# A change to a kernel

A Trainium2 kernel in raw Bass. Each change is traced through the code before it is run; then its result is given, and at the end why.

## The inputs

The reference program's inputs, by name, type and shape:

~~~text
x: float32 [128, 64, 384]
adj: float32 [128, 64, 64]
L0_gnn_W_left: float32 [2, 384, 384]
L0_gnn_W_right: float32 [2, 384, 384]
L0_gnn_W_lin: float32 [2, 384, 384]
L0_gnn_b_lin: float32 [2, 384]
L0_gnn_ln_a: float32 [2, 384]
L0_gnn_ln_b: float32 [2, 384]
L1_gnn_Wl: float32 [2, 384, 384]
L1_gnn_bl: float32 [2, 384]
L1_gnn_Ws: float32 [2, 384, 384]
L1_gnn_bs: float32 [2, 384]
L1_gnn_Wr: float32 [2, 384, 384]
L1_gnn_br: float32 [2, 384]
L1_gnn_ln_w: float32 [2, 384]
L1_gnn_ln_b: float32 [2, 384]
~~~

## The kernel

This version passes the check below. Parts that the changes do not touch are left out, as marked.

~~~python
from contextlib import ExitStack
import numpy as np
import concourse.bass as bass
from concourse import mybir
ALU = mybir.AluOpType
ACT = mybir.ActivationFunctionType
AX = mybir.AxisListType
F32 = mybir.dt.float32
F32R = mybir.dt.float32r
BF16 = mybir.dt.bfloat16
P = 128
NT = 4
TOK = NT * P
STREAMS = 2
UNITS = 4
BIG = 1e30
C_EYE, C_LE, C_GT, C_LT, C_SEL, C_ROWS, C_COLS = 0, 128, 256, 384, 512, 1024, 1152
C_ALL = 1664
def constants_table():
    c = np.zeros((P, C_ALL), np.float32)
    j, i = np.arange(P)[:, None], np.arange(P)[None, :]
    c[:, C_EYE:C_EYE + P] = i == j
# ... lines 23 to 30 left out
    c[0, C_COLS:C_COLS + TOK] = np.tile(-BIG * second, NT)
    c[1, C_COLS:C_COLS + TOK] = np.tile(-BIG * (1 - second), NT)
    return c
def nth(i, unit, per, k):
    return i * (UNITS * per) + (unit * per + k + 1)
def wait(eng, sem, value):
    if isinstance(value, int) and value <= 0:
        return
    eng.wait_ge(sem, value)
class Common:
    def __init__(self, H):
        self.H = H
        self.KO = H // P
        self.HC = H + 2
def three_products(H_hi, H_lo, W_hi, W_lo):
    return ((H_hi, W_hi), (H_hi, W_lo), (H_lo, W_hi))
def gated_layers(nc, cm, x, adj, adj_t, w_left, w_right, w_lin_t, b_lin, ln_a, ln_b, table, x1):
    H, KO, HC = cm.H, cm.KO, cm.HC
    LAYERS = w_left.shape[0]
    B = x.shape[0]
    PASSES = B * x.shape[1] // (TOK * STREAMS)
    SCALE = float(H) ** -0.5
    EPS = 1e-3
    QB, VB = 2 * KO, NT
    WN = QB + 2 * NT
    RING = 4
# ... lines 57 to 61 left out
    with ExitStack() as ctx:
        def sb(name, shape, dt=F32):
            return ctx.enter_context(nc.sbuf_tensor("g_" + name, shape, dt))
        def sem(name):
            return ctx.enter_context(nc.semaphore("g_" + name))
# ... lines 67 to 79 left out
        x_res = [sb(f"x_res{s}", [P, NT, H]) for s in range(STREAMS)]
        z = [sb(f"z{s}", [P, NT, HC]) for s in range(STREAMS)]
        ht_hi = [sb(f"ht_hi{s}", [P, KO, TOK], F32R) for s in range(STREAMS)]
        ht_lo = [sb(f"ht_lo{s}", [P, KO, TOK], F32R) for s in range(STREAMS)]
# ... lines 84 to 105 left out
        work = [ctx.enter_context(nc.psum_tensor(f"g_work{n}", [P, 512], F32)) for n in range(RING)]
        turn = [ctx.enter_context(nc.psum_tensor(f"g_turn{n}", [P, 512], F32)) for n in range(2)]
        score_ps = ctx.enter_context(nc.psum_tensor("g_score_ps", [P, NT, 2, P], F32))
        eye = const[:, C_EYE:C_EYE + P]
        q_hi = qv_hi[:].rearrange("p (m t d i) -> p m t d i", m=KO, t=NT, d=2)
        q_lo = qv_lo[:].rearrange("p (m t d i) -> p m t d i", m=KO, t=NT, d=2)
        v_hi = qv_hi[:, 0:NT * HC].rearrange("p (t h) -> p t h", t=NT)
        v_lo = qv_lo[:, 0:NT * HC].rearrange("p (t h) -> p t h", t=NT)
        const_in, bias_in = sem("const_in"), sem("bias_in")
        stage_in = [sem(f"stage_in{n}") for n in range(2)]
# ... lines 116 to 119 left out
        adj_loaded = [sem(f"adj_loaded{s}") for s in range(STREAMS)]
        stored = [sem(f"stored{s}") for s in range(STREAMS)]
        cleared, powers_set = sem("cleared"), sem("powers_set")
        keep_ready = [sem(f"keep_ready{s}") for s in range(STREAMS)]
        turned, turn_read, ht_ready = sem("turned"), sem("turn_read"), sem("ht_ready")
        work_full, work_free = sem("work_full"), sem("work_free")
        q_hi_ready, score_full, masked, score_ready = sem("q_hi_ready"), sem("score_full"), sem("masked"), sem("score_ready")
        exp_ready, prob_ready, prob_hi_ready, prob_lo_ready = sem("exp_ready"), sem("prob_ready"), sem("prob_hi_ready"), sem("prob_lo_ready")
        v_hi_ready, v_lo_ready, ones_set = sem("v_hi_ready"), sem("v_lo_ready"), sem("ones_set")
# ... lines 129 to 135 left out
        def _(sp):
            def load_x(i, s):
                sp.dma_start(x_in[s][:], x_v[i, s]).then_inc(x_loaded[s], 16)
            def load_adj(i, s):
                for b in range(2):
                    h = slice(b * 64, b * 64 + 64)
                    sp.dma_start(a_tr[s][h, :, h], adj_t_v[i, s, b]).then_inc(adj_loaded[s], 16)
                    sp.dma_start(a_nat[s][h, :, h], adj_v[i, s, b]).then_inc(adj_loaded[s], 16)
            sp.dma_start(const[:], table[:, 0:C_SEL]).then_inc(const_in, 16)
            load_x(0, 0)
            weights = [w for l in range(LAYERS) for w in (w_left[l], w_right[l], w_lin_t[l])]
            for n, w in enumerate(weights):
                if n >= 2:
                    sp.wait_ge(stage_split, n - 1)
                sp.dma_start(stage[n % 2][:], w.rearrange("(k p) o -> p k o", p=P)).then_inc(stage_in[n % 2], 16)
                if n == 1:
                    sp.wait_ge(cleared, 4)
                    load_adj(0, 0)
                    sp.dma_start(bias[:], b_lin.partition_broadcast(P)).then_inc(bias_in, 16)
                    sp.dma_start(gain_f[:], ln_a[0].rearrange("(k p) -> p k", p=P),
                                 allow_slow_non_contiguous=True).then_inc(bias_in, 16)
                    sp.dma_start(shift_f[:], ln_b[0].rearrange("(k p) -> p k", p=P),
                                 allow_slow_non_contiguous=True).then_inc(bias_in, 16)
                    sp.dma_start(gain[:], ln_a[1].partition_broadcast(P)).then_inc(bias_in, 16)
                    sp.dma_start(shift[:], ln_b[1].partition_broadcast(P)).then_inc(bias_in, 16)
                    load_x(0, 1)
                    load_adj(0, 1)
            def one_pass(i, last):
                for s in range(STREAMS):
                    sp.wait_ge(x_loaded[s], 16 * (i + 1))
                    wait(sp, summed, i * (STREAMS * NT) + (s + 1 - STREAMS) * NT)
                    sp.dma_start(x_res[s][:], x_in[s][:]).then_inc(x_copied[s], 16)
                    if not last:
                        sp.wait_ge(turned, nth(i, s, KO, KO - 1))
                        sp.wait_ge(x_copied[s], 16 * (i + 1))
                        load_x(i + 1, s)
                for s in range(STREAMS):
                    if not last:
                        sp.wait_ge(prob_ready, nth(i, 2 + s, 1, 0))
                        load_adj(i + 1, s)
                    sp.wait_ge(x1_ready, i * (STREAMS * NT) + NT * (s + 1))
                    sp.dma_start(x1_v[i, s], z[s][:, :, 0:H]).then_inc(stored[s], 16)
            one_pass(0, False)
            with sp.Fori(1, PASSES - 1) as i:
                one_pass(i, False)
            one_pass(PASSES - 1, True)
            for s in range(STREAMS):
                sp.wait_ge(stored[s], 16 * PASSES)
        @block.tensor
        def _(pe):
            def turn_tokens(i, unit):
                layer, s = divmod(unit % UNITS, STREAMS)
                src = x_in[s] if layer == 0 else z[s]
                if layer == 0:
                    pe.wait_ge(x_loaded[s], i * 16 + 16 * (unit // UNITS + 1))
                else:
                    pe.wait_ge(z_ready, i * (STREAMS * NT) + NT * (s + 1))
                for k in range(KO):
                    wait(pe, turn_read, nth(i, unit, KO, k - 2))
                    bank = turn[(unit * KO + k) % 2]
                    for t in range(NT):
                        mm = pe.transpose(bank[:, t * P:(t + 1) * P], src[:, t, k * P:(k + 1) * P], eye)
                    mm.then_inc(turned, 1)
            def work_bank(i, unit, j):
                wait(pe, work_free, nth(i, unit, WN, j - RING))
                return work[(unit * WN + j) % RING]
            def queries(i, unit):
                layer, s = divmod(unit % UNITS, STREAMS)
                pe.wait_ge(ht_ready, nth(i, unit, KO, KO - 1))
                for d in range(2):
                    pe.wait_ge(stage_split, 3 * layer + d + 1)
                    for m in range(KO):
                        bank = work_bank(i, unit, d * KO + m)
                        pairs = [(w[:, layer, d, k, m * P:(m + 1) * P], h[s][:, k, :])
                                 for k in range(KO) for w, h in three_products(wq_hi, wq_lo, ht_hi, ht_lo)]
                        for n, (w, h) in enumerate(pairs):
                            mm = pe.matmul(bank[:], w, h, start=(n == 0), stop=(n == len(pairs) - 1))
                        mm.then_inc(work_full, 1)
            def scores(i, unit):
                s = unit % STREAMS
                pe.wait_ge(work_free, nth(i, unit, WN, QB - 1))
                wait(pe, score_ready, nth(i, unit, 1, -1))
                for t in range(NT):
                    pairs = [(h[s][:, m, t * P:(t + 1) * P], q[:, m, t, :, :])
# ... lines 220 to 233 left out
            def contexts(i, unit):
                pe.wait_ge(prob_lo_ready, nth(i, unit, 1, 0))
                pe.wait_ge(ones_set, nth(i, unit, 1, 0))
                for t in range(NT):
                    pe.wait_ge(v_lo_ready, nth(i, unit, NT, t))
                    bank = work_bank(i, unit, QB + VB + t)
                    for n, (p, v) in enumerate(three_products(prob_hi, prob_lo, v_hi, v_lo)):
                        mm = pe.matmul(bank[:, 0:HC], p[:, t, :], v[:, t, :], start=(n == 0), stop=(n == 2))
                    mm.then_inc(work_full, 1)
            def one_pass(i, last):
                for unit in range(UNITS):
                    more = not (last and unit == UNITS - 1)
                    if more:
                        turn_tokens(i, unit + 1)
                    values(i, unit)
                    contexts(i, unit)
                    if more:
                        queries(i, unit + 1)
                        scores(i, unit + 1)
# ... lines 253 to 255 left out
            scores(0, 0)
            with pe.Fori(0, PASSES - 1) as i:
                one_pass(i, False)
            one_pass(PASSES - 1, True)
        @block.scalar
        def _(act):
            def turn_out(i, unit, k):
                layer, s = divmod(unit % UNITS, STREAMS)
                act.wait_ge(turned, nth(i, unit, KO, k))
                wait(act, ht_ready, nth(i, unit, KO, k - KO))
                bank = turn[(unit * KO + k) % 2]
                for out in (ht_full[:, k, :], ht_hi[s][:, k, :]):
                    if layer == 0:
                        op = nc.scalar.activation(out, bank[:], ACT.Copy)
                    else:
                        op = nc.scalar.activation(out, bank[:], ACT.Relu, bias=shift_f[:, k:k + 1],
                                                  scale=gain_f[:, k:k + 1])
                op.then_inc(turn_read, 1)
            def queries_hi(i, unit):
                for j in range(QB):
                    d, m = divmod(j, KO)
                    act.wait_ge(work_full, nth(i, unit, WN, j))
                    nc.scalar.activation(q_hi[:, m, :, d, :], work[(unit * WN + j) % RING][:], ACT.Copy)\
                        .then_inc(q_hi_ready, 1)
            def exponentials(i, unit):
                act.wait_ge(score_ready, nth(i, unit, 1, 0))
                nc.scalar.activation(prob[:], score_l[:], ACT.Exp, scale=SCALE).then_inc(exp_ready, 1)
            def probabilities_hi(i, unit):
                act.wait_ge(prob_ready, nth(i, unit, 1, 0))
                nc.scalar.activation(prob_hi[:], prob[:], ACT.Copy).then_inc(prob_hi_ready, 1)
            def values_hi(i, unit):
                for t in range(NT):
                    act.wait_ge(work_free, nth(i, unit, WN, QB + t))
                    nc.scalar.activation(v_hi[:, t, 0:H], v_full[:, t, :], ACT.Copy).then_inc(v_hi_ready, 1)
            def contexts_out(i, unit):
                layer, s = divmod(unit, STREAMS)
                if layer == 0:
                    wait(act, stored[s], i * 16)
                for t in range(NT):
                    j = QB + VB + t
                    act.wait_ge(work_full, nth(i, unit, WN, j))
                    nc.scalar.activation(z[s][:, t, :], work[(unit * WN + j) % RING][:, 0:HC], ACT.Copy)\
                        .then_inc(ctx_ready, 1)
            def one_pass(i, last):
                for unit in range(UNITS):
                    more = not (last and unit == UNITS - 1)
                    if more:
                        turn_out(i, unit + 1, 0)
                    exponentials(i, unit)
                    if more:
                        turn_out(i, unit + 1, 1)
                    probabilities_hi(i, unit)
                    if more:
                        turn_out(i, unit + 1, 2)
                    values_hi(i, unit)
                    contexts_out(i, unit)
                    if more:
                        queries_hi(i, unit + 1)
            for k in range(KO):
                turn_out(0, 0, k)
            queries_hi(0, 0)
            act.wait_ge(bias_in, 16 * 5)
            with act.Fori(0, PASSES - 1) as i:
                one_pass(i, False)
            one_pass(PASSES - 1, True)
        @block.gpsimd
        def _(pool):
            def keep_masks(i, s):
                pool.wait_ge(adj_loaded[s], 64 * (i + 1))
                wait(pool, score_ready, nth(i, s, 1, -2))
                tri = [const[:, c:c + P].unsqueeze(1).to_broadcast([P, NT, P]) for c in (C_LE, C_GT)]
                nc.gpsimd.tensor_tensor(keep_l[s][:], a_tr[s][:], tri[0], ALU.mult)
                nc.gpsimd.tensor_tensor(a_nat[s][:], a_nat[s][:], tri[1], ALU.mult).then_inc(keep_ready[s], 1)
            def values_lo(i, unit):
                for t in range(NT):
                    pool.wait_ge(v_hi_ready, nth(i, unit, NT, t))
                    nc.gpsimd.tensor_tensor(v_lo[:, t, 0:H], v_full[:, t, :], v_hi[:, t, 0:H].bitcast(F32),
                                            ALU.subtract).then_inc(v_lo_ready, 1)
                    if t == 0:
                        nc.gpsimd.memset(v_hi[:, :, H:HC].bitcast(F32), 1.0)
                        nc.gpsimd.memset(v_lo[:, :, H:HC].bitcast(F32), 0.0).then_inc(ones_set, 1)
            def roots(i, unit):
                pool.wait_ge(var_ready, nth(i, unit, 1, 0))
                nc.gpsimd.tensor_tensor(sigma[:], var[:], powers[:, 0, :], ALU.pow).then_inc(sigma_ready, 1)
                if unit >= STREAMS:
                    pool.wait_ge(fvar_ready, i * STREAMS + unit - 1)
                    nc.gpsimd.tensor_tensor(frstd[:], fvar[:], powers[:, 1, :], ALU.pow).then_inc(frstd_ready, 1)
            def one_pass(i, last):
                for unit in range(UNITS):
                    values_lo(i, unit)
                    if unit == 0:
                        keep_masks(i, 1)
                    if unit == UNITS - 1 and not last:
                        keep_masks(i + 1, 0)
                    roots(i, unit)
            for s in range(STREAMS):
                nc.gpsimd.memset(a_tr[s][:], 0.0).then_inc(cleared, 1)
                nc.gpsimd.memset(a_nat[s][:], 0.0).then_inc(cleared, 1)
            nc.gpsimd.memset(powers[:, 0, :], 0.5)
            nc.gpsimd.memset(powers[:, 1, :], -0.5).then_inc(powers_set, 1)
            pool.wait_ge(powers_set, 1)
            pool.wait_ge(const_in, 16)
            keep_masks(0, 0)
            with pool.Fori(0, PASSES - 1) as i:
                one_pass(i, False)
            one_pass(PASSES - 1, True)
        @block.vector
        def _(dve):
            def split_weight(n):
                layer, which = divmod(n, 3)
                hi, lo = ((wq_hi[:, layer, which], wq_lo[:, layer, which]) if which < 2
                          else (wv_hi[:, layer], wv_lo[:, layer]))
                dve.wait_ge(stage_in[n % 2], 16 * (n // 2 + 1))
                nc.vector.tensor_copy(hi, stage[n % 2][:]).then_inc(stage_half, 1)
                dve.wait_ge(stage_half, n + 1)
                nc.vector.tensor_tensor(lo, stage[n % 2][:], hi.bitcast(F32), ALU.subtract)\
                    .then_inc(stage_split, 1)
            def turn_lo(i, unit, k):
                s = unit % STREAMS
                dve.wait_ge(turn_read, nth(i, unit, KO, k))
                nc.vector.tensor_tensor(ht_lo[s][:, k, :], ht_full[:, k, :], ht_hi[s][:, k, :].bitcast(F32),
                                        ALU.subtract).then_inc(ht_ready, 1)
            def query_lo(i, unit, j):
                d, m = divmod(j, KO)
                dve.wait_ge(q_hi_ready, nth(i, unit, QB, j))
                bank = work[(unit * WN + j) % RING][:].rearrange("p (t i) -> p t i", t=NT)
                nc.vector.tensor_tensor(q_lo[:, m, :, d, :], bank, q_hi[:, m, :, d, :].bitcast(F32),
                                        ALU.subtract).then_inc(work_free, 1)
            def mask_scores(i, unit):
# ... lines 385 to 390 left out
                dve.wait_ge(masked, nth(i, unit, 1, 0))
                nc.vector.tensor_tensor(score_l[:], score_l[:], score_r[:], ALU.add).then_inc(score_ready, 1)
            def probabilities(i, unit):
                s = unit % STREAMS
                dve.wait_ge(exp_ready, nth(i, unit, 1, 0))
                nc.vector.tensor_tensor(prob[:], prob[:], a_tr[s][:], ALU.mult).then_inc(prob_ready, 1)
            def probabilities_lo(i, unit):
                dve.wait_ge(prob_hi_ready, nth(i, unit, 1, 0))
                nc.vector.tensor_tensor(prob_lo[:], prob[:], prob_hi[:].bitcast(F32), ALU.subtract)\
                    .then_inc(prob_lo_ready, 1)
            def biased_values(i, unit):
                layer = unit // STREAMS
                for t in range(NT):
                    j = QB + t
                    dve.wait_ge(work_full, nth(i, unit, WN, j))
                    nc.vector.tensor_tensor(v_full[:, t, :], work[(unit * WN + j) % RING][:, 0:H],
                                            bias[:, layer, :], ALU.add).then_inc(work_free, 1)
            def context_stats(i, unit):
                for t in range(NT):
                    dve.wait_ge(ctx_ready, nth(i, unit, NT, t))
                    nc.vector.bn_stats(stats[:, t, :], work[(unit * WN + QB + VB + t) % RING][:, 0:H])\
                        .then_inc(work_free, 1)
# ... lines 413 to 431 left out
            def centre(i, s):
                for t in range(NT):
                    nc.vector.scalar_tensor_tensor(z[s][:, t, 0:H], z[s][:, t, 0:H], mv[:, t, 0:1], gain[:],
                                                   ALU.subtract, ALU.mult).then_inc(centred, 1)
            def scale_shift(i, s):
                for t in range(NT):
                    dve.wait_ge(centred, i * (STREAMS * NT) + s * NT + t + 1)
                    nc.vector.scalar_tensor_tensor(z[s][:, t, 0:H], z[s][:, t, 0:H], rstd[:, t:t + 1], shift[:],
                                                   ALU.mult, ALU.add).then_inc(scaled, 1)
            def add_residual(i, s):
                dve.wait_ge(x_copied[s], 16 * (i + 1))
                for t in range(NT):
                    dve.wait_ge(scaled, i * (STREAMS * NT) + s * NT + t + 1)
                    nc.vector.scalar_tensor_tensor(z[s][:, t, 0:H], z[s][:, t, 0:H], 0.0, x_res[s][:, t, :],
                                                   ALU.max, ALU.add).then_inc(summed, 1)
            def final_stats(i, s):
                for t in range(NT):
                    dve.wait_ge(summed, i * (STREAMS * NT) + s * NT + t + 1)
                    nc.vector.bn_stats(fstats[:, t, :], z[s][:, t, 0:H]).then_inc(fstats_ready, 1)
            def final_var(i, s):
                dve.wait_ge(fstats_ready, i * (STREAMS * NT) + (s + 1) * NT)
                nc.vector.memset(fvar[:], 1e-5)
                for t in range(NT):
                    op = nc.vector.bn_aggr(fmv[:, t, :], fstats[:, t, :])
                op.then_inc(fmean_ready, 1)
                dve.wait_ge(fmean_ready, i * STREAMS + s + 1)
                nc.vector.tensor_tensor(fvar[:], fvar[:], fmv[:, :, 1], ALU.add).then_inc(fvar_ready, 1)
            def final_scale(i, s):
                dve.wait_ge(frstd_ready, i * STREAMS + s + 1)
                for t in range(NT):
                    nc.vector.tensor_scalar(z[s][:, t, 0:H], z[s][:, t, 0:H], fmv[:, t, 0:1], frstd[:, t:t + 1],
                                            ALU.subtract, ALU.mult).then_inc(x1_ready, 1)
            def one_pass(i, last):
                for unit in range(UNITS):
                    more = not (last and unit == UNITS - 1)
                    layer, s = divmod(unit, STREAMS)
                    mask_scores(i, unit)
                    if more:
                        turn_lo(i, unit + 1, 0)
                    probabilities(i, unit)
                    if more:
                        turn_lo(i, unit + 1, 1)
                    probabilities_lo(i, unit)
                    if more:
                        turn_lo(i, unit + 1, 2)
                    biased_values(i, unit)
                    context_stats(i, unit)
                    normalise(i, unit)
                    steps = [centre, scale_shift, add_residual, final_stats, final_var, final_scale]
                    for j in range(QB):
                        if more:
                            query_lo(i, unit + 1, j)
                        if layer == 1:
                            steps[j](i, s)
# ... lines 486 to 494 left out
            for n in range(3, 6):
                split_weight(n)
            with dve.Fori(0, PASSES - 1) as i:
                one_pass(i, False)
            one_pass(PASSES - 1, True)
def softmax_layers(nc, cm, x1, adj_t, w_nbr_t, b_nbr, ln_w, ln_b, table, out):
    H, KO, HC = cm.H, cm.KO, cm.HC
    LAYERS = w_nbr_t[0].shape[0]
    PASSES = x1.shape[0] // (TOK * STREAMS)
    SCALE = float(H) ** -0.5
    SIDES = 3
    VB = NT * SIDES
    WN = VB + NT
    RING = 4
    VF = 4
    EARLY = 2
# ... lines 511 to 514 left out
    with ExitStack() as ctx:
        def sb(name, shape, dt=F32):
            return ctx.enter_context(nc.sbuf_tensor("s_" + name, shape, dt))
        def sem(name):
            return ctx.enter_context(nc.semaphore("s_" + name))
# ... lines 520 to 539 left out
        ht_full = sb("ht_full", [P, KO, TOK])
        v_hi = sb("v_hi", [P, NT, 2, HC], F32R)
        v_lo = sb("v_lo", [P, NT, 2, HC], F32R)
        v_full = sb("v_full", [P, VF, H])
        v_own = sb("v_own", [P, NT, H])
# ... lines 545 to 553 left out
        near = sb("near", [P, NT])
        total = sb("total", [P, NT])
        var = sb("var", [P, NT])
        rstd = sb("rstd", [P, NT])
# ... lines 558 to 560 left out
        work = [ctx.enter_context(nc.psum_tensor(f"s_work{n}", [P, 512], F32)) for n in range(RING)]
        turn = [ctx.enter_context(nc.psum_tensor(f"s_turn{n}", [P, 512], F32)) for n in range(2)]
        score_ps = ctx.enter_context(nc.psum_tensor("s_score_ps", [P, NT, P], F32))
        small_ps = ctx.enter_context(nc.psum_tensor("s_small_ps", [P, 512], F32))
        sum_ps = small_ps[:, P:P + NT]
        eye = const[:, C_EYE:C_EYE + P]
        def over_tiles(c):
            return const[:, c:c + P].unsqueeze(1).to_broadcast([P, NT, P])
# ... lines 569 to 573 left out
        adj_loaded = [sem(f"adj_loaded{s}") for s in range(STREAMS)]
        stored = [sem(f"stored{s}") for s in range(STREAMS)]
        cleared, power_set, ones_set, rows_cast = sem("cleared"), sem("power_set"), sem("ones_set"), sem("rows_cast")
        turned, turn_read, ht_ready = sem("turned"), sem("turn_read"), sem("ht_ready")
# ... lines 578 to 581 left out
        diag_ready, own_ready = sem("diag_ready"), sem("own_ready")
        v_hi_ready, v_lo_ready, ctx_ready, near_ready = sem("v_hi_ready"), sem("v_lo_ready"), sem("ctx_ready"), sem("near_ready")
        stats_ready, mean_ready, total_ready, var_ready, rstd_ready, z_ready = (
            sem("stats_ready"), sem("mean_ready"), sem("total_ready"), sem("var_ready"), sem("rstd_ready"), sem("z_ready"))
# ... lines 586 to 588 left out
        def value_job(j):
            return divmod(j, SIDES)
        def freed(i, unit, j):
            return nth(i, unit, WN, j) + RING
# ... lines 593 to 595 left out
        def _(sp):
            def load_x(i, s):
                sp.dma_start(x_in[s][:], x_v[i, s]).then_inc(x_loaded[s], 16)
            def load_adj(i, s):
                for b in range(2):
                    h = slice(b * 64, b * 64 + 64)
                    sp.dma_start(a_tr[s][h, :, h], adj_t_v[i, s, b]).then_inc(adj_loaded[s], 16)
            sp.dma_start(const[:], table[:, 0:C_SEL]).then_inc(const_in, 16)
            load_x(0, 0)
            sp.dma_start(rows_f[:], table[0:NT, C_SEL:C_ALL]).then_inc(const_in, 16)
            weights = [w_nbr_t[n][l] for l in range(LAYERS) for n in range(SIDES)]
            for n, w in enumerate(weights):
                if n >= 2:
                    sp.wait_ge(stage_split, n - 1)
                sp.dma_start(stage[n % 2], w.rearrange("(k p) o -> p k o", p=P)).then_inc(stage_in[n % 2], 16)
                if n == 1:
                    sp.wait_ge(cleared, 2)
                    load_adj(0, 0)
                    for m in range(SIDES):
                        sp.dma_start(bias[:, m], b_nbr[m].partition_broadcast(P)).then_inc(bias_in, 16)
                    sp.dma_start(gain_f[:], ln_w[0].rearrange("(k p) -> p k", p=P),
                                 allow_slow_non_contiguous=True).then_inc(bias_in, 16)
                    sp.dma_start(shift_f[:], ln_b[0].rearrange("(k p) -> p k", p=P),
                                 allow_slow_non_contiguous=True).then_inc(bias_in, 16)
                    sp.dma_start(gain[:], ln_w[1].partition_broadcast(P)).then_inc(bias_in, 16)
                    sp.dma_start(shift[:], ln_b[1].partition_broadcast(P)).then_inc(bias_in, 16)
                    load_x(0, 1)
                    load_adj(0, 1)
            def one_pass(i, last):
                for s in range(STREAMS):
                    sp.wait_ge(x_loaded[s], 16 * (i + 1))
                    wait(sp, summed, i * (STREAMS * NT) + (s + 1 - STREAMS) * NT)
                    sp.dma_start(x_res[s][:], x_in[s][:]).then_inc(x_copied[s], 16)
                    if not last:
                        sp.wait_ge(turned, nth(i, s, KO, KO - 1))
                        sp.wait_ge(x_copied[s], 16 * (i + 1))
                        load_x(i + 1, s)
                for s in range(STREAMS):
                    if not last:
                        sp.wait_ge(own_ready, nth(i, 2 + s, 1, 0))
                        load_adj(i + 1, s)
                    sp.wait_ge(out_ready, i * (STREAMS * NT) + NT * (s + 1))
                    sp.dma_start(out_v[i, s], z[s][:]).then_inc(stored[s], 16)
            one_pass(0, False)
            with sp.Fori(1, PASSES - 1) as i:
                one_pass(i, False)
            one_pass(PASSES - 1, True)
            for s in range(STREAMS):
                sp.wait_ge(stored[s], 16 * PASSES)
        @block.tensor
        def _(pe):
            def turn_tokens(i, unit):
                layer, s = divmod(unit % UNITS, STREAMS)
                src = x_in[s] if layer == 0 else z[s]
                if layer == 0:
                    pe.wait_ge(x_loaded[s], i * 16 + 16 * (unit // UNITS + 1))
                else:
                    pe.wait_ge(z_ready, i * (STREAMS * NT) + NT * (s + 1))
                for k in range(KO):
                    wait(pe, turn_read, nth(i, unit, KO, k - 2))
                    bank = turn[(unit * KO + k) % 2]
                    for t in range(NT):
                        mm = pe.transpose(bank[:, t * P:(t + 1) * P], src[:, t, k * P:(k + 1) * P], eye)
                    mm.then_inc(turned, 1)
            def work_bank(i, unit, j):
                pe.wait_ge(work_free, freed(i, unit, j - RING))
                return work[(unit * WN + j) % RING]
            def scores(i, unit):
                s = unit % STREAMS
                pe.wait_ge(ht_ready, nth(i, unit, KO, KO - 1))
                wait(pe, exp_ready, nth(i, unit, 1, -1))
                pe.matmul(score_ps[:], block_rows[:], block_cols[:], start=True, stop=False,
                          skip_group_check=True)
                for t in range(NT):
                    tile = slice(t * P, (t + 1) * P)
                    for k in range(KO):
                        for a, b in three_products(ht_hi[s], ht_lo[s], ht_hi[s], ht_lo[s]):
                            mm = pe.matmul(score_ps[:, t, :], a[:, k, tile], b[:, k, tile], start=False,
                                           stop=False, skip_group_check=True)
                mm.then_inc(score_full, 1)
            def turn_max(i, unit):
                pe.wait_ge(max_ready, nth(i, unit, 1, 0))
                wait(pe, near_ready, nth(i, unit, 1, -1))
                pe.transpose(small_ps[0:NT, 0:P], row_max[:], eye).then_inc(max_turned, 1)
            def subtract_max(i, unit):
                pe.wait_ge(neg_ready, nth(i, unit, 1, 0))
                for t in range(NT):
                    mm = pe.matmul(score_ps[:, t, :], pick_row[:, t, :], neg_max[:], start=False,
                                   stop=(t == NT - 1), skip_group_check=True)
                mm.then_inc(shifted, 1)
            def row_sums(i, unit):
                pe.wait_ge(exp_ready, nth(i, unit, 1, 0))
                for t in range(NT):
                    mm = pe.matmul(sum_ps[:, t:t + 1], expo[:, t, :], one[:], start=True, stop=True)
                mm.then_inc(sums_full, 1)
            def values(i, unit, j):
                layer, s = divmod(unit, STREAMS)
                t, side = value_job(j)
                pe.wait_ge(stage_split, SIDES * layer + side + 1)
                bank = work_bank(i, unit, j)
                pairs = [(h[s][:, k, t * P:(t + 1) * P], w[:, layer, side, k, :])
                         for k in range(KO) for h, w in three_products(ht_hi, ht_lo, w_hi, w_lo)]
                for n, (h, w) in enumerate(pairs):
                    mm = pe.matmul(bank[:, 0:H], h, w, start=(n == 0), stop=(n == len(pairs) - 1))
                mm.then_inc(work_full, 1)
            def contexts(i, unit):
                pe.wait_ge(prob_lo_ready, nth(i, unit, 2, 1))
                for t in range(NT):
                    pe.wait_ge(v_lo_ready, nth(i, unit, 2 * NT, 2 * t + 1))
                    bank = work_bank(i, unit, VB + t)
                    pairs = [(p[n][:, t, :], v[:, t, n, :])
                             for n in range(2) for p, v in three_products(prob_hi, prob_lo, v_hi, v_lo)]
                    for n, (p, v) in enumerate(pairs):
                        mm = pe.matmul(bank[:, 0:HC], p, v, start=(n == 0), stop=(n == len(pairs) - 1))
                    mm.then_inc(work_full, 1)
            def one_pass(i, last):
                for unit in range(UNITS):
                    more = not (last and unit == UNITS - 1)
                    values(i, unit, 0)
                    turn_max(i, unit)
                    values(i, unit, 1)
                    values(i, unit, 2)
                    subtract_max(i, unit)
                    for j in range(3, 6):
                        values(i, unit, j)
                    row_sums(i, unit)
                    for j in range(6, 9):
                        values(i, unit, j)
                    if more:
                        turn_tokens(i, unit + 1)
                    for j in range(9, VB):
                        values(i, unit, j)
                    contexts(i, unit)
                    if more:
                        scores(i, unit + 1)
# ... lines 731 to 734 left out
            scores(0, 0)
            with pe.Fori(0, PASSES - 1) as i:
                one_pass(i, False)
            one_pass(PASSES - 1, True)
        @block.scalar
        def _(act):
            def turn_out(i, unit, k):
                layer, s = divmod(unit % UNITS, STREAMS)
                act.wait_ge(turned, nth(i, unit, KO, k))
                wait(act, ht_ready, nth(i, unit, KO, k - KO))
                bank = turn[(unit * KO + k) % 2]
                for out_ in (ht_full[:, k, :], ht_hi[s][:, k, :]):
                    if layer == 0:
                        op = nc.scalar.activation(out_, bank[:], ACT.Copy)
                    else:
                        op = nc.scalar.activation(out_, bank[:], ACT.Relu, bias=shift_f[:, k:k + 1],
                                                  scale=gain_f[:, k:k + 1])
                op.then_inc(turn_read, 1)
            def negate_max(i, unit):
                act.wait_ge(max_turned, nth(i, unit, 1, 0))
                nc.scalar.activation(neg_max[:], small_ps[0:NT, 0:P], ACT.Copy, scale=-1.0).then_inc(neg_ready, 1)
            def exponentials(i, unit):
                act.wait_ge(shifted, nth(i, unit, 1, 0))
                nc.scalar.activation(expo[:], score_ps[:], ACT.Exp, scale=SCALE).then_inc(exp_ready, 1)
            def probabilities_hi(i, unit):
                for n in range(2):
                    act.wait_ge(prob_ready, nth(i, unit, 2, n))
                    nc.scalar.activation(prob_hi[n][:], prob[n][:], ACT.Copy).then_inc(prob_hi_ready, 1)
            def values_hi(i, unit, t):
                for n in range(2):
                    act.wait_ge(work_free, freed(i, unit, t * SIDES + n))
                    nc.scalar.activation(v_hi[:, t, n, 0:H], v_full[:, (2 * t + n) % VF, :], ACT.Copy)\
                        .then_inc(v_hi_ready, 1)
            def one_pass(i, last):
                for unit in range(UNITS):
                    more = not (last and unit == UNITS - 1)
                    negate_max(i, unit)
                    values_hi(i, unit, 0)
                    exponentials(i, unit)
                    values_hi(i, unit, 1)
                    probabilities_hi(i, unit)
                    values_hi(i, unit, 2)
                    if more:
                        for k in range(KO):
                            turn_out(i, unit + 1, k)
                    values_hi(i, unit, 3)
            act.wait_ge(const_in, 32)
            nc.scalar.activation(pick_row[:].rearrange("r t i -> r (t i)"), rows_f[:, 0:TOK], ACT.Copy)\
                .then_inc(rows_cast, 1)
            nc.scalar.activation(block_rows[:], rows_f[0:2, C_ROWS - C_SEL:C_COLS - C_SEL], ACT.Copy)\
                .then_inc(rows_cast, 1)
            nc.scalar.activation(block_cols[:], rows_f[0:2, C_COLS - C_SEL:C_ALL - C_SEL], ACT.Copy)\
                .then_inc(rows_cast, 1)
            for k in range(KO):
                turn_out(0, 0, k)
            act.wait_ge(bias_in, 16 * (SIDES + 4))
            with act.Fori(0, PASSES - 1) as i:
                one_pass(i, False)
            one_pass(PASSES - 1, True)
        @block.gpsimd
        def _(pool):
            def values_lo(i, unit, t):
                for n in range(2):
                    pool.wait_ge(v_hi_ready, nth(i, unit, 2 * NT, 2 * t + n))
                    nc.gpsimd.tensor_tensor(v_lo[:, t, n, 0:H], v_full[:, (2 * t + n) % VF, :],
                                            v_hi[:, t, n, 0:H].bitcast(F32), ALU.subtract).then_inc(v_lo_ready, 1)
            def roots(i, unit):
                pool.wait_ge(var_ready, nth(i, unit, 1, 0))
                nc.gpsimd.tensor_tensor(rstd[:], var[:], power[:], ALU.pow).then_inc(rstd_ready, 1)
            def final_roots(i, s):
                pool.wait_ge(fvar_ready, i * STREAMS + s + 1)
                nc.gpsimd.tensor_tensor(frstd[:], fvar[:], power[:], ALU.pow).then_inc(frstd_ready, 1)
            def one_pass(i, last):
                for unit in range(UNITS):
                    for t in range(EARLY, NT):
                        values_lo(i, unit, t)
                    roots(i, unit)
                    if not (last and unit == UNITS - 1):
                        for t in range(EARLY):
                            values_lo(i, unit + 1, t)
                    if unit >= STREAMS:
                        final_roots(i, unit - STREAMS)
            for s in range(STREAMS):
                nc.gpsimd.memset(a_tr[s][:], 0.0).then_inc(cleared, 1)
            nc.gpsimd.memset(v_hi[:, :, :, H:HC].bitcast(F32), 1.0)
            nc.gpsimd.memset(v_lo[:, :, :, H:HC].bitcast(F32), 0.0)
            nc.gpsimd.memset(one[:], 1.0).then_inc(ones_set, 1)
            nc.gpsimd.memset(power[:], -0.5).then_inc(power_set, 1)
            pool.wait_ge(power_set, 1)
            for t in range(EARLY):
                values_lo(0, 0, t)
            with pool.Fori(0, PASSES - 1) as i:
                one_pass(i, False)
            one_pass(PASSES - 1, True)
        @block.vector
        def _(dve):
            def split_weight(n):
                layer, side = divmod(n, SIDES)
                hi, lo = w_hi[:, layer, side], w_lo[:, layer, side]
                dve.wait_ge(stage_in[n % 2], 16 * (n // 2 + 1))
                nc.vector.tensor_copy(hi, stage[n % 2]).then_inc(stage_half, 1)
                dve.wait_ge(stage_half, n + 1)
                nc.vector.tensor_tensor(lo, stage[n % 2], hi.bitcast(F32), ALU.subtract)\
                    .then_inc(stage_split, 1)
            def turn_lo(i, unit, k):
                s = unit % STREAMS
                dve.wait_ge(turn_read, nth(i, unit, KO, k))
                nc.vector.tensor_tensor(ht_lo[s][:, k, :], ht_full[:, k, :], ht_hi[s][:, k, :].bitcast(F32),
                                        ALU.subtract).then_inc(ht_ready, 1)
            def maximum(i, unit):
                dve.wait_ge(score_full, nth(i, unit, 1, 0))
                nc.vector.tensor_reduce(row_max[:], score_ps[:], AX.X, ALU.max).then_inc(max_ready, 1)
            def biased_value(i, unit, j):
                layer = unit // STREAMS % LAYERS
                t, side = value_job(j)
                dve.wait_ge(work_full, nth(i, unit, WN, j))
                if side < 2:
                    if 2 * t >= VF:
                        dve.wait_ge(v_lo_ready, nth(i, unit, 2 * NT, 2 * t + side - VF))
                    dst = v_full[:, (2 * t + side) % VF, :]
                else:
                    dst = v_own[:, t, :]
                nc.vector.tensor_tensor(dst, work[(unit * WN + j) % RING][:, 0:H], bias[:, side, layer, :],
                                        ALU.add).then_inc(work_free, 1)
            def biased_values(i, unit, t):
                for side in range(SIDES):
                    biased_value(i, unit, t * SIDES + side)
            def probabilities(i, unit):
                s = unit % STREAMS
                dve.wait_ge(exp_ready, nth(i, unit, 1, 0))
                if unit < STREAMS:
                    dve.wait_ge(adj_loaded[s], 32 * (i + 1))
                wait(dve, sums_full, nth(i, unit, 1, 0))
                nc.vector.tensor_tensor(expo[:], expo[:], a_tr[s][:], ALU.mult).then_inc(squared, 1)
                dve.wait_ge(squared, nth(i, unit, 1, 0))
                for n, c in enumerate((C_LT, C_GT)):
                    nc.vector.tensor_tensor(prob[n][:], expo[:], over_tiles(c), ALU.mult).then_inc(prob_ready, 1)
                nc.vector.tensor_tensor(expo[:], expo[:], over_tiles(C_EYE), ALU.mult).then_inc(diag_ready, 1)
                dve.wait_ge(diag_ready, nth(i, unit, 1, 0))
                nc.vector.tensor_reduce(own[:], expo[:], AX.X, ALU.add).then_inc(own_ready, 1)
            def probabilities_lo(i, unit):
                for n in range(2):
                    dve.wait_ge(prob_hi_ready, nth(i, unit, 2, n))
                    nc.vector.tensor_tensor(prob_lo[n][:], prob[n][:], prob_hi[n][:].bitcast(F32), ALU.subtract)\
                        .then_inc(prob_lo_ready, 1)
            def contexts_out(i, unit):
                layer, s = divmod(unit, STREAMS)
                if layer == 0:
                    wait(dve, stored[s], i * 16)
                dve.wait_ge(own_ready, nth(i, unit, 1, 0))
                for t in range(NT):
                    j = VB + t
                    bank = work[(unit * WN + j) % RING]
                    dve.wait_ge(work_full, nth(i, unit, WN, j))
                    nc.vector.tensor_copy(near[:, t:t + 1], bank[:, H:H + 1])
                    nc.vector.scalar_tensor_tensor(z[s][:, t, :], v_own[:, t, :], own[:, t:t + 1], bank[:, 0:H],
                                                   ALU.mult, ALU.add).then_inc(work_free, 1)
                    dve.wait_ge(work_free, freed(i, unit, j))
                    nc.vector.bn_stats(stats[:, t, :], z[s][:, t, :]).then_inc(stats_ready, 1)
            def normalise(i, unit):
                layer, s = divmod(unit, STREAMS)
                dve.wait_ge(sums_full, nth(i, unit, 1, 0))
                dve.wait_ge(stats_ready, nth(i, unit, NT, NT - 1))
                nc.vector.scalar_tensor_tensor(total[:], sum_ps, 1e-10, near[:], ALU.mult, ALU.add)\
                    .then_inc(near_ready, 1)
                for t in range(NT):
                    op = nc.vector.bn_aggr(mv[:, t, :], stats[:, t, :])
                op.then_inc(mean_ready, 1)
                dve.wait_ge(near_ready, nth(i, unit, 1, 0))
                nc.vector.tensor_tensor(total[:], total[:], own[:], ALU.add).then_inc(total_ready, 1)
                dve.wait_ge(total_ready, nth(i, unit, 2, 0))
                nc.vector.scalar_tensor_tensor(total[:], total[:], 1e-12, total[:], ALU.mult, ALU.mult)\
                    .then_inc(total_ready, 1)
                dve.wait_ge(total_ready, nth(i, unit, 2, 1))
                dve.wait_ge(mean_ready, nth(i, unit, 1, 0))
                nc.vector.tensor_tensor(var[:], mv[:, :, 1], total[:], ALU.add).then_inc(var_ready, 1)
                if layer == 0:
                    dve.wait_ge(rstd_ready, nth(i, unit, 1, 0))
                    for t in range(NT):
                        nc.vector.tensor_scalar(z[s][:, t, :], z[s][:, t, :], mv[:, t, 0:1],
                                                rstd[:, t:t + 1], ALU.subtract, ALU.mult).then_inc(z_ready, 1)
            def centre(i, s):
                for t in range(NT):
                    nc.vector.scalar_tensor_tensor(z[s][:, t, :], z[s][:, t, :], mv[:, t, 0:1], gain[:],
                                                   ALU.subtract, ALU.mult).then_inc(centred, 1)
            def scale_shift(i, s):
                dve.wait_ge(rstd_ready, nth(i, STREAMS + s, 1, 0))
                for t in range(NT):
                    dve.wait_ge(centred, i * (STREAMS * NT) + s * NT + t + 1)
                    nc.vector.scalar_tensor_tensor(z[s][:, t, :], z[s][:, t, :], rstd[:, t:t + 1], shift[:],
                                                   ALU.mult, ALU.add).then_inc(scaled, 1)
            def add_residual(i, s):
                dve.wait_ge(x_copied[s], 16 * (i + 1))
                for t in range(NT):
                    dve.wait_ge(scaled, i * (STREAMS * NT) + s * NT + t + 1)
                    nc.vector.scalar_tensor_tensor(z[s][:, t, :], z[s][:, t, :], 0.0, x_res[s][:, t, :],
                                                   ALU.max, ALU.add).then_inc(summed, 1)
            def final_stats(i, s):
                for t in range(NT):
                    dve.wait_ge(summed, i * (STREAMS * NT) + s * NT + t + 1)
                    nc.vector.bn_stats(stats[:, t, :], z[s][:, t, :]).then_inc(fstats_ready, 1)
            def final_var(i, s):
                dve.wait_ge(fstats_ready, i * (STREAMS * NT) + (s + 1) * NT)
                nc.vector.memset(fvar[:], 1e-5)
                for t in range(NT):
                    op = nc.vector.bn_aggr(fmv[:, t, :], stats[:, t, :])
                op.then_inc(fmean_ready, 1)
                dve.wait_ge(fmean_ready, i * STREAMS + s + 1)
                nc.vector.tensor_tensor(fvar[:], fvar[:], fmv[:, :, 1], ALU.add).then_inc(fvar_ready, 1)
            def final_scale(i, s):
                dve.wait_ge(frstd_ready, i * STREAMS + s + 1)
                for t in range(NT):
                    nc.vector.tensor_scalar(z[s][:, t, :], z[s][:, t, :], fmv[:, t, 0:1], frstd[:, t:t + 1],
                                            ALU.subtract, ALU.mult).then_inc(out_ready, 1)
            def one_pass(i, last):
                for unit in range(UNITS):
                    more = not (last and unit == UNITS - 1)
                    layer, s = divmod(unit, STREAMS)
                    probabilities(i, unit)
                    biased_values(i, unit, 2)
                    probabilities_lo(i, unit)
                    if more:
                        for k in range(KO):
                            turn_lo(i, unit + 1, k)
                    biased_values(i, unit, 3)
                    contexts_out(i, unit)
                    normalise(i, unit)
                    steps = [centre, scale_shift, add_residual, final_stats, final_var, final_scale]
                    if more:
                        maximum(i, unit + 1)
                    for n in range(EARLY * SIDES):
                        if more:
                            biased_value(i, unit + 1, n)
                        if layer == 1:
                            steps[n](i, s)
            nc.vector.memset(near[:], 0.0).then_inc(work_free, RING)
            split_weight(0)
            for k in range(KO):
                turn_lo(0, 0, k)
            for n in range(1, 6):
                split_weight(n)
            dve.wait_ge(bias_in, 16 * (SIDES + 4))
            maximum(0, 0)
            biased_values(0, 0, 0)
            biased_values(0, 0, 1)
            with dve.Fori(0, PASSES - 1) as i:
                one_pass(i, False)
            one_pass(PASSES - 1, True)
def resnorm_graph_blocks(nc, x, adj, adj_t, w, table, out):
    B, S, H = x.shape
    assert S == P // 2 and H % P == 0 and B * S % (TOK * STREAMS) == 0
    x1 = nc.dram_tensor("x1", (B * S, H), F32).ap()
    cm = Common(H)
    gated_layers(nc, cm, x, adj, adj_t, w["L0_gnn_W_left"], w["L0_gnn_W_right"], w["L0_gnn_W_lin"],
                 w["L0_gnn_b_lin"], w["L0_gnn_ln_a"], w["L0_gnn_ln_b"], table, x1)
    softmax_layers(nc, cm, x1, adj_t, [w["L1_gnn_Wl"], w["L1_gnn_Wr"], w["L1_gnn_Ws"]],
                   [w["L1_gnn_bl"], w["L1_gnn_br"], w["L1_gnn_bs"]], w["L1_gnn_ln_w"], w["L1_gnn_ln_b"], table, out)
_TURNED = ["L0_gnn_W_lin", "L1_gnn_Wl", "L1_gnn_Wr", "L1_gnn_Ws"]
_STRAIGHT = ["L0_gnn_W_left", "L0_gnn_W_right", "L0_gnn_b_lin", "L0_gnn_ln_a", "L0_gnn_ln_b",
             "L1_gnn_bl", "L1_gnn_bs", "L1_gnn_br", "L1_gnn_ln_w", "L1_gnn_ln_b"]
def kernel(**inputs):
    import numpy as _np
    import concourse.bacc as _bacc
    from concourse import mybir as _mybir
    from concourse.bass_utils import run_bass_kernel_spmd as _run
    host = {n: _np.ascontiguousarray(inputs[n]) for n in ["x", "adj"] + _STRAIGHT}
    host["adj_t"] = _np.ascontiguousarray(_np.transpose(_np.asarray(inputs["adj"]), (0, 2, 1)))
# ... lines 1002 to 1005 left out
    ap = {n: nc.dram_tensor(f"in_{n}", a.shape, _mybir.dt.from_np(a.dtype), kind="ExternalInput").ap()
          for n, a in host.items()}
    out = nc.dram_tensor("out_0", host["x"].shape, F32, kind="ExternalOutput").ap()
# ... lines 1009 to 1012 left out
~~~

## The check

Each version is built for the chip and then run in the instruction-level simulator with its race detector on. The run must end, and the outputs must be finite and agree with the reference within bounds. A version can fail by a data race, a semaphore race, a deadlock, NaN or inf, wrong values, a read of memory that it has not written, or a refusal by the build. The simulator fills memory that was never written with NaN and refuses most reads of bytes that still belong to an earlier tile. The race detector takes semaphore waits and drains, with what follows from them, as order. Queue order serves between TensorE's matmuls and transposes, except in the row-tile case below; on another engine it does not order a compute instruction's write after an earlier compute instruction's read, whatever the distance. It also counts as data races, when nothing orders them, two engines on one PSUM bank and 32-partition quadrant, reads included; two matmuls from different row tiles of one tiling mode into one bank and quadrant; and two Pool instructions in which different Q7 cores both read or both write the same 16 partitions, the cores being counted from each operand's start partition. A wait on an engine's compute instruction covers its earlier compute instructions. Most reads of SBUF or PSUM bytes last written under another tensor's name are refused, padding included.

## Change 1, to the kernel above

~~~diff
--- before.py
+++ after.py
@@ -180,7 +180,7 @@
                 one_pass(i, False)
             one_pass(PASSES - 1, True)
             for s in range(STREAMS):
-                sp.wait_ge(stored[s], 16 * PASSES)
+                sp.wait_ge(stored[s], 16 * (PASSES + 1))
         @block.tensor
         def _(pe):
             def turn_tokens(i, unit):
@@ -290,7 +290,7 @@
             def contexts_out(i, unit):
                 layer, s = divmod(unit, STREAMS)
                 if layer == 0:
-                    wait(act, stored[s], i * 16)
+                    act.wait_ge(stored[s], 16 * (i + 1))
                 for t in range(NT):
                     j = QB + VB + t
                     act.wait_ge(work_full, nth(i, unit, WN, j))
@@ -322,7 +322,6 @@
         def _(pool):
             def keep_masks(i, s):
                 pool.wait_ge(adj_loaded[s], 64 * (i + 1))
-                wait(pool, score_ready, nth(i, s, 1, -2))
                 tri = [const[:, c:c + P].unsqueeze(1).to_broadcast([P, NT, P]) for c in (C_LE, C_GT)]
                 nc.gpsimd.tensor_tensor(keep_l[s][:], a_tr[s][:], tri[0], ALU.mult)
                 nc.gpsimd.tensor_tensor(a_nat[s][:], a_nat[s][:], tri[1], ALU.mult).then_inc(keep_ready[s], 1)
@@ -350,6 +349,7 @@
                     roots(i, unit)
             for s in range(STREAMS):
                 nc.gpsimd.memset(a_tr[s][:], 0.0).then_inc(cleared, 1)
+                nc.gpsimd.memset(z[s][:, 0, 0:1], 0.0).then_inc(stored[s], 16)
                 nc.gpsimd.memset(a_nat[s][:], 0.0).then_inc(cleared, 1)
             nc.gpsimd.memset(powers[:, 0, :], 0.5)
             nc.gpsimd.memset(powers[:, 1, :], -0.5).then_inc(powers_set, 1)
@@ -641,7 +641,7 @@
                 one_pass(i, False)
             one_pass(PASSES - 1, True)
             for s in range(STREAMS):
-                sp.wait_ge(stored[s], 16 * PASSES)
+                sp.wait_ge(stored[s], 16 * (PASSES + 1))
         @block.tensor
         def _(pe):
             def turn_tokens(i, unit):
@@ -675,7 +675,7 @@
                 mm.then_inc(score_full, 1)
             def turn_max(i, unit):
                 pe.wait_ge(max_ready, nth(i, unit, 1, 0))
-                wait(pe, near_ready, nth(i, unit, 1, -1))
+                pe.wait_ge(near_ready, nth(i, unit, 1, 0))
                 pe.transpose(small_ps[0:NT, 0:P], row_max[:], eye).then_inc(max_turned, 1)
             def subtract_max(i, unit):
                 pe.wait_ge(neg_ready, nth(i, unit, 1, 0))
@@ -816,8 +816,8 @@
                         final_roots(i, unit - STREAMS)
             for s in range(STREAMS):
                 nc.gpsimd.memset(a_tr[s][:], 0.0).then_inc(cleared, 1)
-            nc.gpsimd.memset(v_hi[:, :, :, H:HC].bitcast(F32), 1.0)
-            nc.gpsimd.memset(v_lo[:, :, :, H:HC].bitcast(F32), 0.0)
+            nc.gpsimd.memset(v_hi[:, :, :, H:HC].bitcast(F32), 1.0).then_inc(stored[0], 16)
+            nc.gpsimd.memset(v_lo[:, :, :, H:HC].bitcast(F32), 0.0).then_inc(stored[1], 16)
             nc.gpsimd.memset(one[:], 1.0).then_inc(ones_set, 1)
             nc.gpsimd.memset(power[:], -0.5).then_inc(power_set, 1)
             pool.wait_ge(power_set, 1)
@@ -880,7 +880,7 @@
             def contexts_out(i, unit):
                 layer, s = divmod(unit, STREAMS)
                 if layer == 0:
-                    wait(dve, stored[s], i * 16)
+                    dve.wait_ge(stored[s], 16 * (i + 1))
                 dve.wait_ge(own_ready, nth(i, unit, 1, 0))
                 for t in range(NT):
                     j = VB + t
@@ -900,7 +900,7 @@
                 for t in range(NT):
                     op = nc.vector.bn_aggr(mv[:, t, :], stats[:, t, :])
                 op.then_inc(mean_ready, 1)
-                dve.wait_ge(near_ready, nth(i, unit, 1, 0))
+                dve.wait_ge(near_ready, nth(i, unit, 1, 1))
                 nc.vector.tensor_tensor(total[:], total[:], own[:], ALU.add).then_inc(total_ready, 1)
                 dve.wait_ge(total_ready, nth(i, unit, 2, 0))
                 nc.vector.scalar_tensor_tensor(total[:], total[:], 1e-12, total[:], ALU.mult, ALU.mult)\
@@ -968,6 +968,7 @@
                         if layer == 1:
                             steps[n](i, s)
             nc.vector.memset(near[:], 0.0).then_inc(work_free, RING)
+            nc.vector.memset(total[:], 0.0).then_inc(near_ready, 1)
             split_weight(0)
             for k in range(KO):
                 turn_lo(0, 0, k)
~~~

### Trace

1. Hunks in order.
 - Gated SP tail: the final wait on `stored[s]` goes from `16 * PASSES` to `16 * (PASSES + 1)`.
 - Gated ACT `contexts_out`: `wait(act, stored[s], i * 16)` becomes `act.wait_ge(stored[s], 16 * (i + 1))`.
 - Gated Pool `keep_masks`: the wait on `score_ready` with `nth(i, s, 1, -2)` is gone. Buffers: `keep_l[s]`, `a_nat[s]`.
 - Gated Pool prologue: new memset of `z[s][:, 0, 0:1]`, adding 16 to `stored[s]`.
 - Softmax SP tail: the same `PASSES + 1`.
 - Softmax PE `turn_max`: the `near_ready` index goes from -1 to 0.
 - Softmax Pool prologue: the `v_hi` and `v_lo` memsets now add 16 to `stored[0]` and `stored[1]`.
 - Softmax DVE `contexts_out`: `stored[s]` at `16 * (i + 1)`.
 - Softmax DVE `normalise`: the `near_ready` index goes from 0 to 1.
 - Softmax DVE prologue: new memset of `total`, adding 1 to `near_ready`.

2. Gated `stored[s]` counts. The memset gives 16 and each store `sp.dma_start(x1_v[i, s], ...)` gives 16. ACT at i=0 wants 16, which is the memset alone. At i=1 it wants 32, the memset and store 0. At i=PASSES-1 it wants 16*PASSES, the memset and PASSES-1 stores. The SP tail wants 16*(PASSES+1), all of them. The counts agree throughout.

3. Could ACT's wait at i be met by store i in place of the memset or an earlier store? Store i is issued after SP passes `x1_ready`, which DVE raises in `final_scale` of pass i. That work depends on `ctx_ready` of pass i, raised by ACT behind this very wait. At i=0 only the Pool memset can supply 16. At i=1 the total available before ACT passes is exactly 32, so every one of the 16 engine increments of store 0 must have arrived. No substitution is possible, and the Pool increment is ordered before the first DMA increment on the same semaphore.

4. The DMA rule needs a look here. The Trainium skill's DMA page advises a dedicated semaphore that is 0 at first DMA use, and waits on multiples of 16. Here `stored[s]` holds 16 when the first store uses it. The waits remain multiples of 16, and they ask for full totals. A compute increment above 1 already exists in `nc.vector.memset(near[:], 0.0).then_inc(work_free, RING)`, so the step size is accepted for an engine instruction. Whether a builder check exists for mixed use is not shown in the printed lines. By arithmetic, no wait goes wrong. This stays a residual doubt and not a fault.

5. The new Pool memset of `z[s]`: who else touches those bytes? `z[s]` is SBUF fp32 `[P, NT, HC]`, and the slice is `[P, 1]`, which is legal for Pool. The first other access is ACT's `activation(z[s][:, t, :], ...)` in pass 0, unit s, after `stored[s] >= 16`. That write follows the memset by the wait and overwrites column 0 through t=0. PE reads `z[s]` in `turn_tokens` of layer 1 only after `z_ready`, downstream of ACT. Neighbours on Pool write `a_tr[s]` and `a_nat[s]`, different tensors. `sp.wait_ge(cleared, 4)` still counts four increments. Nothing overlaps.

6. The removed wait in `keep_masks`. Its value was 4i + s - 1. With `score_ready` equal to 4i+u+1 after unit u of pass i, this is the score of unit 2+s of pass i-1, the last reader of `keep_l[s]` and `a_nat[s]` before the overwrite. At i=0 the value was -1 or 0, so nothing was required. Is the order for i=1 still held? The remaining wait is `adj_loaded[s] >= 64 * (i + 1)`, or 128 at i=1. Each `load_adj` has four DMAs of 16, or 64, so 128 needs all four of `load_adj(1, s)`. SP issues these after `sp.wait_ge(prob_ready, nth(0, 2 + s, 1, 0))`, or 3+s. DVE raises that in `probabilities`, behind `exp_ready`. ACT raises `exp_ready` in `exponentials`, behind `score_ready >= 3+s`. The old value was 4+s-1 = 3+s, the same score.

7. The mask reads themselves are in the partly left-out `mask_scores`. Its printed end waits on `masked` and then raises `score_ready`, and a wait on an engine's compute instruction covers its earlier compute instructions. The chain from step 6 therefore covers at least what the removed wait covered. A middle trip, i=2, s=1: the old value is 8, unit 3 of pass 1. `adj_loaded[1] >= 192` needs `load_adj(2, 1)` behind `prob_ready >= 8`, again the same unit. In the last pass, `keep_masks(PASSES-1, 0)` is called from the last loop trip and `load_adj(PASSES-1, s)` is issued in pass PASSES-2 with `last` false. The line `sp.wait_ge(prob_ready, nth(i, 2 + s, 1, 0))` makes the removed wait redundant.

8. Softmax `stored`. Pool's first memsets have no wait before them, so `stored[0]` and `stored[1]` reach 16 at once. DVE `contexts_out` at layer 0 waits 16, 32, ..., 16*PASSES on stream s. The store of pass i follows `out_ready` of pass i, downstream of that wait, so again it cannot substitute. The tail total 16*(PASSES+1) matches one memset and PASSES stores per stream. `ones_set` remains on the later Pool memset of `one`. The PE wait on it falls in left-out lines, and its value does not change.

9. `near_ready` in `turn_max`. Increments: 1 from the memset of `total`, then one per `normalise`. After unit u of pass i the count is 4i+u+2. PE at (0,0) wants 1: the memset. At (0,1) it wants 2: the memset and unit 0. At (1,0) it wants 5: the memset and units 0 to 3. The last, (PASSES-1, 3), wants 4*PASSES: everything up to unit 2 of that pass. Each is the previous unit's read of `sum_ps`, as before. The write of `small_ps[0:NT, 0:P]` therefore still follows DVE's read in the same bank.

10. `near_ready` in `normalise`. The wait is 4i+u+2, and the instruction just above raises the count to exactly that. At (0,0) it wants 2: the memset gives 1 and the `scalar_tensor_tensor` gives the second. The next add thus reads a finished `total`. Had the index stayed 0, the prefill would have met it early, but the diff shifts it. DVE does not wait for anything beyond its own queue, so no cycle arises.

11. The memset of `total`: is it ordered before the first write of `total` in `normalise(0, 0)`? DVE first waits on `sums_full >= 1`. PE raises this in `row_sums`, queued after `turn_max`, whose `pe.wait_ge(near_ready, 1)` follows the memset. A wait orders the two writes. The memset's neighbour `memset(near)` touches another tensor. Later WAR on `near` by `tensor_copy` is held by the shifted `near_ready` wait. WAR on `total` is still held by the `var_ready` to `rstd_ready` chain, with DVE's waits on `rstd_ready` in layer 0 and in `scale_shift`.

12. Weighing. Every prefilled semaphore has all its printed waits shifted by the same amount, and the removed wait is implied by a DMA chain. The riskiest new access is Pool's write of `z[s][:, 0, 0:1]`, closed by `act.wait_ge(stored[s], 16 * (i + 1))`. The remaining doubt is a semaphore shared by Pool and DMA increments, where the counts are exact. The forecast is that the version passes.

Verdict before the run: it passes the check (chance of passing: 88 in 100).

### Result

The version passed the check.

## Why change 1 passed

A near version failed with a data race:

~~~text
RaceCondition: Single-core race (core 0)
WRITE(s_z1) without proper synchronization with prior op WRITE(s_z1) which is Pool instruction #289, but this WRITE is only synchronized with Pool instructions through #285. The current op is SDMA packets on HWDGE queue of SP (qSPDynamicHW) engines 0,1,2,3,4,5,6,7,8,9,10,11,12,13,14,15 (#128 on engine 0).
Prior Instruction I-6102 :  PL Memset out=[dt.float32@s_z1_set:[[1536, 128], [1, 1]]] mode=Const constant=0  update:S[s_stored1]+=16
[cut]
~~~

From that version to this one:

~~~diff
--- before.py
+++ after.py
@@ -817,7 +817,6 @@
             for s in range(STREAMS):
                 nc.gpsimd.memset(a_tr[s][:], 0.0).then_inc(cleared, 1)
-                nc.gpsimd.memset(z[s][:, 0, 0:1], 0.0).then_inc(stored[s], 16)
-            nc.gpsimd.memset(v_hi[:, :, :, H:HC].bitcast(F32), 1.0)
-            nc.gpsimd.memset(v_lo[:, :, :, H:HC].bitcast(F32), 0.0)
+            nc.gpsimd.memset(v_hi[:, :, :, H:HC].bitcast(F32), 1.0).then_inc(stored[0], 16)
+            nc.gpsimd.memset(v_lo[:, :, :, H:HC].bitcast(F32), 0.0).then_inc(stored[1], 16)
             nc.gpsimd.memset(one[:], 1.0).then_inc(ones_set, 1)
             nc.gpsimd.memset(power[:], -0.5).then_inc(power_set, 1)
~~~

The place most easily broken is the extra 16 on `stored[s]` in the softmax prologue: some instruction must give it before any DMA does, without writing bytes already in use. Here the existing memsets of `v_hi[:, :, :, H:HC]` and `v_lo[:, :, :, H:HC]` carry it, so no new write appears. `values_hi` and `values_lo` write only columns `0:H`.

The near version gave it from `memset(z[s][:, 0, 0:1], 0.0)`. The message names that memset of `s_z1` (Pool #289) against a later write of `s_z1` by a DMA on SP's queue, ordered only through Pool #285. SP's printed early writes include `sp.dma_start(stage[n % 2], ...)`, which for n = 0 and 1 has no wait on Pool; `sp.wait_ge(cleared, 2)` follows it. Likely `stage` is a view of `z` here; its definition is left out. The message's step of 1536 equals `NT * H` for H = 384.

The rule is the check's: except between TensorE's matmuls and transposes outside the row-tile case, the race detector needs semaphore waits or drains, with what follows from them, between two writers of the same bytes. In the gated part the same kind of memset is safe: ACT waits `stored[s]` at 16 before its first write of `z[s]`. For `near_ready`, the shifted wait `nth(i, unit, 1, 1)` needs 4i+u+2, reached only after the current `scalar_tensor_tensor`.

The trace in hindsight. The forecast was right. Steps 2, 3, 8, 9 and 10 decided it, with steps 6 and 7 for the removed wait. Recounted: `keep_masks` once waited for 4i+s-1, which is 3+s at i=1, the value SP awaits on `prob_ready`; for i=2, s=1 both are 8. `near_ready` at the last `turn_max` needs 4*PASSES, and 1+4*(PASSES-1)+3 gives it.

Step 7 leaned on the partly left-out `mask_scores`, step 8 on the left-out `ones_set` wait.

The result settles step 4's doubt for build and simulator only. The skill's DMA page wants a semaphore at 0 at first DMA use, while `stored[s]` stands at 16; the chip is not run.

To carry over. When a semaphore is prefilled by a memset, check that every wait on it shifts equally and that the memset's bytes have no unordered other writer, such as an early weight load into a buffer that may be a view of the same tensor.
